# A change to a kernel

A Trainium2 kernel in raw Bass. Each change is traced through the code before it is run; then its result is given, and at the end why.

## The inputs

From the reference program:

~~~python
kernel_name = 'mk_decoder_preln_d1_seqx_r8_5bb291'
~~~

The reference program's inputs, by name, type and shape:

~~~text
x: float32 [8, 256, 128]
ctx_1024: float32 [8, 256, 128]
L0_attn_norm_w: float32 [128]
L0_attn_Wq: float32 [128, 1024]
L0_attn_Wkv: float32 [128, 2048]
L0_attn_Wout: float32 [1024, 128]
L0_attn_Wg: float32 [128, 16]
L0_ffn_Wg: float32 [128, 12]
L0_ffn_Wup: float32 [12, 128, 512]
L0_ffn_bup: float32 [12, 512]
L0_ffn_Wdown: float32 [12, 512, 128]
L0_ffn_bdown: float32 [12, 128]
~~~

## The kernel

This version passes the check below. Parts that the changes do not touch are left out, as marked.

~~~python
from contextlib import ExitStack
import numpy as np
import concourse.bass as bass
from concourse import mybir
F32 = mybir.dt.float32
F32R = mybir.dt.float32r
BF16 = mybir.dt.bfloat16
I32 = mybir.dt.int32
ALU = mybir.AluOpType
ACT = mybir.ActivationFunctionType
AX = mybir.AxisListType
P = 128
B, S, D = 8, 256, 128
T = S // P
NT = B * T
H, DH = 16, 64
PAIRS = H // 2
BLOCKS = 3
RH, RD = 16, 8
HALF = RH * RD * RD // 2
E, HID, TOPK = 12, 512, 3
HC = HID // P
N = B * S
SLOTS = 256
HALVES = SLOTS // P
TILES = (N * TOPK + E * (SLOTS - 1)) // SLOTS
DEPTH = 6
AHEAD = 4
GROUPS = -(-TILES // DEPTH)
TILES = GROUPS * DEPTH
CAP = N + SLOTS
PAD = S + SLOTS
ROWS = E * CAP + SLOTS
ROW = D + 1
SKIP = 1 << 20
FOUT = 4
SCALE = DH ** -0.5
NEG = -3.0e38
FOUND = 3.0e38
LN_EPS = 1e-5
RMS_EPS = float(np.finfo(np.float32).eps)
MAGIC = float(0x5F3759DF)
MAX8 = 8
LGW = E + MAX8
def retention_tables():
    half = RD // 2
    base = (np.arange(0, RD, 2, dtype=np.float32) + np.float32(0.4 * RD)) / np.float32(1.4 * RD)
    pos = np.arange(S, dtype=np.float32)
    scale = base[None, :] ** (pos / np.float32(512.0))[:, None]
    inv = np.float32(1.0) / np.float32(10000.0) ** (np.arange(half, dtype=np.float32) / np.float32(half))
    angle = pos[:, None] * inv[None, :]
    gamma = np.float32(1.0) - np.exp(np.linspace(np.log(1 / 32), np.log(1 / 512), RH)).astype(np.float32)
    decay = gamma.astype(np.float64)[None, :] ** np.arange(S)[:, None]
    sign = np.tile([-1.0, 1.0], half)
    out = []
    for s, g in ((scale, decay), (1.0 / scale, 1.0 / decay)):
        for f, w in ((np.cos(angle), np.ones(RD)), (np.sin(angle), sign)):
            t = np.repeat(f.astype(np.float64) * s, 2, axis=1) * w
            out.append((g[:, :, None] * t[:, None, :]).reshape(S, RH * RD))
    return np.stack(out).reshape(4, T, P, D).transpose(2, 0, 1, 3).astype(np.float32).copy()
def bc(ap, dim, n):
    shape = list(ap.shape)
    return ap.unsqueeze(dim).broadcast_to(shape[:dim] + [n] + shape[dim:])
def decoder(nc, x, ctx, norm_w, wq, wkv, wout, wg, f_wg, f_wup, f_bup, f_wdown, f_bdown, tables, out):
    with ExitStack() as stack:
        def sb(name, shape, dt=F32):
            return stack.enter_context(nc.sbuf_tensor(name, shape, dt))
        def bank(name):
            return stack.enter_context(nc.psum_tensor(name, [P, 512], F32))
        def sem(name):
            return stack.enter_context(nc.semaphore(name))
# ... lines 72 to 104 left out
        xrn = sb("xrn", [P, T, D])
        gexp = sb("gexp", [P, T, H])
        gate1 = sb("gate1", [P, T, H])
        gate = sb("gate", [P, T, H])
# ... lines 109 to 115 left out
        oT = sb("oT", [P, PAIRS, T, P])
# ... lines 117 to 195 left out
        sc = stack.enter_context(nc.psum_tensor("sc", [P, 3, 512], F32))
        zb = bank("zb")
        tb = [bank("tb_a"), bank("tb_b")]
        ob = bank("ob")
        xb = bank("xb")
        ffn_up = [[sc[:, 0, :], sc[:, 2, :]], tb]
        ffn_T = [xb, sc[:, 1, :]]
        FIRST, OTHERS = slice(0, P), slice(P, H * DH)
        def score_bank(w, h):
            return 1 if h else 2 * w
        def score_place(w, h):
            return score_bank(w, h) - w
# ... lines 208 to 217 left out
        stat1 = sem("stat1")
        pe_S, pe_T, pe_PV, pe_Z, pe_XT, pe_G, pe_V, pe_OUT, pe_RET, pe_XN, pe_LG = (
            sem(n) for n in ("pe_S", "pe_T", "pe_PV", "pe_Z", "pe_XT", "pe_G", "pe_V", "pe_OUT",
                             "pe_RET", "pe_XN", "pe_LG"))
        v_nm, v_split, v_xlo, v_rg, v_norm, v_V, v_x1, v_x2, v_xn2, v_ret, v_xc3, v_xn3, v_lg, v_dl, v_xrn, v_chain = (
            sem(n) for n in ("v_nm", "v_split", "v_xlo", "v_rg", "v_norm", "v_V", "v_x1", "v_x2", "v_xn2", "v_ret", "v_xc3", "v_xn3",
                             "v_lg", "v_dl", "v_xrn", "v_chain"))
        a_P, a_PA, a_qk, a_hi_wv, a_PT, a_V, a_xT, a_xN, a_ge, a_xn3T, a_el = (
            sem(n) for n in ("a_P", "a_PA", "a_qk", "a_hi_wv", "a_PT", "a_V", "a_xT", "a_xN", "a_ge", "a_xn3T", "a_el"))
        p_kv, p_q, p_sum, p_ret, p_pack, p_keep, p_cell, p_chain = (
            sem(n) for n in ("p_kv", "p_q", "p_sum", "p_ret", "p_pack", "p_keep", "p_cell", "p_chain"))
# ... lines 229 to 231 left out
        xs = nc.dram_tensor("tokens_by_expert", (ROWS, ROW), F32, kind="Internal").ap()
        ys = nc.dram_tensor("results_by_token", (TOPK * N, D), F32, kind="Internal").ap()
        def at(b, per, k):
            if isinstance(b, tuple):
                return b[0] * per + (b[1] * per + k)
            return b * per + k
        def wait(eng, s, value):
            if not isinstance(value, int) or value > 0:
                eng.wait_ge(s, value)
        def back(b):
            return (b[0], b[1] - 1) if isinstance(b, tuple) else b - 1
        def after(b):
            return (b[0], b[1] + 1) if isinstance(b, tuple) else b + 1
        def tile_of(b, t):
            return (b[0] * T + (b[1] * T + t)) if isinstance(b, tuple) else b * T + t
        def lagged(cur, prev, s, lag):
            b = cur if s >= lag else prev
            if b is None:
                return None
            return b, (s - lag) % PAIRS
# ... lines 252 to 274 left out
            def load(g):
                for u in range(DEPTH):
                    t = (g[0] * DEPTH + (g[1] * DEPTH + u)) if isinstance(g, tuple) else g * DEPTH + u
                    wait(sp, f_y, at(back(g), DEPTH, u + 1) if g != 0 else 0)
                    r = sp.value_load(plan[0:1, 0, bass.ds(t, 1)], min_val=0, max_val=E * CAP)
                    e = sp.value_load(plan[0:1, 1, bass.ds(t, 1)], min_val=0, max_val=E - 1)
                    sp.dma_start(wup_sb[:, u, :], f_wup[bass.ds(e, 1)].rearrange("a p n -> p (a n)")).then_inc(ld_e[u], 16)
                    sp.dma_start(wdn_sb[:, u, :, :], dn_v[bass.ds(e, 1)].rearrange("a p c d -> p (a c) d")).then_inc(ld_e[u], 16)
                    if g == 0 and u == 0:
                        sp.wait_ge(dispatched, (1 + B * T * TOPK) * 16)
                    sp.dma_start(xg[:, u, :, :], xs[bass.ds(r, SLOTS), :].rearrange("(a p) w -> p a w", p=P)).then_inc(ld_e[u], 16)
# ... lines 286 to 302 left out
        def _(pool):
# ... lines 304 to 322 left out
            pool.iota(steps256[:, :], [[SLOTS, N // SLOTS]], base=0, channel_multiplier=0, **exact).then_inc(tables_ready, 1)
            pool.iota(tau[:, :], [[1, TILES]], base=0, channel_multiplier=0, **exact).then_inc(tables_ready, 1)
            pool.iota(result_row[:, :, :], [[P, T], [N, TOPK]], base=0, channel_multiplier=1).then_inc(tables_ready, 1)
            pool.memset(padding[:, :, 0:D], 0.0).then_inc(tables_ready, 1)
            pool.iota(padding[:, :, D:ROW].bitcast(I32), [[0, PAD // P], [0, 1]], base=SKIP, channel_multiplier=0).then_inc(tables_ready, 1)
            pool.affine_select(out=upto[:, :, :], in_=upto[:, :, :], compare_op=ALU.is_ge, fill=0.0, base=0,
                               pattern=[[1, E], [-1, E]], channel_multiplier=0).then_inc(tables_ready, 1)
            pool.wait_ge(tables_ready, 6)
            pool.dma_start(xs[E * CAP:ROWS, :].rearrange("(a p) w -> p a w", p=P), padding[:, 0:SLOTS // P, :]).then_inc(dispatched, 16)
            pool.memset(spare_p[:, :], 0.0).then_inc(p_cell, 1)
            pool.wait_ge(ld_tab, 16)
            pool.wait_ge(v_split, 5)
            LINKS = 3 + 1 + 3
            BASE = 6
            def rotate(b, link0, src, dst, which):
                c, s = tab[:, 2 * which], tab[:, 2 * which + 1]
                def pairs(a):
                    return a.rearrange("p t (n two) -> p t n two", two=2)
                pool.tensor_tensor(kq1[:, :, :], src[:, :, :], c, ALU.mult).then_inc(p_chain, 1)
                for a, o in ((0, 1), (1, 0)):
                    pool.tensor_tensor(pairs(kq2[:, :, :])[:, :, :, a], pairs(src[:, :, :])[:, :, :, o],
                                       pairs(s)[:, :, :, a], ALU.mult).then_inc(p_chain, 1)
                pool.wait_ge(p_chain, at(b, LINKS, BASE + link0 + 3))
                return pool.tensor_tensor(dst[:, :, :], kq1[:, :, :], kq2[:, :, :], ALU.add)
            def outer(b):
                pool.wait_ge(ld_ctx, at(b, 16, 16))
                wait(pool, pe_RET, at(b, 4, 0))
                rotate(b, 0, ctx_b, kt, 1).then_inc(p_chain, 1)
                pool.wait_ge(p_chain, at(b, LINKS, BASE + 4))
                for t in range(T):
                    k = kt[:, t, :].rearrange("p (h d) -> p h d", h=RH)
                    v = ctx_b[:, t, :].rearrange("p (h e) -> p h e", h=RH)
                    o = kv[:, t, :, :].rearrange("p a (h d e) -> p (a h) d e", d=RD, e=RD)
                    ins = pool.tensor_tensor(o, bc(k, 3, RD), bc(v, 2, RD), ALU.mult)
                ins.then_inc(p_kv, 1)
            def retained(b):
                for t in range(T):
                    for half in range(2):
                        pool.wait_ge(v_ret, at(b, 4, 2 * t + half + 1))
                        n = 2 * (2 * t + half)
                        q4, q2 = sum4[:, :, :], sum2[:, :, :]
                        pr = prod[:, half, :].rearrange("p (n d) -> p n d", d=RD)
                        pool.tensor_tensor(q4, pr[:, :, 0:4], pr[:, :, 4:8], ALU.add).then_inc(p_sum, 1)
                        pool.wait_ge(p_sum, at(b, 8, n + 1))
                        pool.tensor_tensor(q2, q4[:, :, 0:2], q4[:, :, 2:4], ALU.add).then_inc(p_sum, 1)
                        pool.wait_ge(p_sum, at(b, 8, n + 2))
                        pool.tensor_tensor(ret[:, t, half * 64:(half + 1) * 64], q2[:, :, 0], q2[:, :, 1], ALU.add).then_inc(p_ret, 1)
            def queries(b):
                pool.wait_ge(v_xn2, at(b, 1, 1))
                rotate(b, 4, xn2, qt, 0).then_inc(p_q, 1)
            def carry(n):
                return pool.tensor_tensor(spare_p[:, n:n + 1], tri[:, 0:1], tri[:, 0:1], ALU.mult)
            def pack(b):
                pool.wait_ge(v_xn3, at(b, 1, 1))
                wait(pool, dispatched, at(b, 16 * T * TOPK, 16))
                carry(0)
                for t in range(T):
                    ins = pool.tensor_copy(packed[:, t, :, 0:D], bc(xn3[:, t, :], 1, TOPK))
                ins.then_inc(p_pack, 1)
            def dispatch(b):
                if b == B - 1:
                    pool.wait_ge(padded, E * 16)
                pool.wait_ge(v_slot, at(b, 1, 1))
                pool.wait_ge(p_pack, at(b, 1, 1))
                carry(1)
                for t in range(T):
                    for k in range(TOPK):
                        pool.indirect_dma_start(
                            out=xs, out_offset=bass.IndirectOffsetOnAxis(ap=slot_i[:, t, k:k + 1], axis=0),
                            in_=packed[:, t, k, :], in_offset=None).then_inc(dispatched, 16)
            def keep(b):
                pool.wait_ge(v_x2, at(b, 1, 1))
                carry(2)
                pool.tensor_copy(x_all[:, bass.ds(tile_of(b, 0), T), :], x2b[:, :, :]).then_inc(p_keep, 1)
            outer(0)
            with pool.Fori(0, B - 1) as i:
                queries((i, 0))
                retained((i, 0))
                keep((i, 0))
                pack((i, 0))
                outer((i, 1))
                dispatch((i, 0))
            queries(B - 1)
            retained(B - 1)
            keep(B - 1)
            pack(B - 1)
            dispatch(B - 1)
            def send(g):
                for u in range(DEPTH):
                    pool.wait_ge(p_cell, at(g, DEPTH, u + 1))
                    pool.wait_ge(f_y, at(g, DEPTH, u + 1))
                    carry(3).then_inc(p_cell, 1)
                    for a in range(HALVES):
                        pool.indirect_dma_start(
                            out=ys, out_offset=bass.IndirectOffsetOnAxis(ap=row_i[:, u, a:a + 1], axis=0),
                            in_=y_sb[:, u, a, :], in_offset=None,
                            bounds_check=TOPK * N - 1, oob_is_err=False).then_inc(scattered[u], 16)
            with pool.Fori(0, GROUPS) as i:
                send((i, 0))
        @block.scalar
        def _(act):
            act.dma_start(wq_sb[:, :], wq).then_inc(ld_wq, 16)
            act.dma_start(normw_sb[:, :], norm_w.rearrange("(p a) -> p a", a=1)).then_inc(ld_n, 16)
            act.dma_start(wg_sb[:, :], wg).then_inc(ld_g, 16)
            def high_q(c):
                act.activation(wqk_hi[:, 0, c], wq_sb[:, c], ACT.Copy, scale=SCALE).then_inc(a_wqk, 1)
            def high_k(c):
                act.activation(wqk_hi[:, 1, c], wkv_sb[:, c], ACT.Copy).then_inc(a_wqk, 1)
            def xT_out(b):
                act.wait_ge(pe_XT, at(b, 1, 1))
                act.activation(xN[:, :], zb[:, S:2 * S], ACT.Copy, scale=normw_sb[:, 0:1])
                act.activation(xN_hi[:, :], zb[:, S:2 * S], ACT.Copy, scale=normw_sb[:, 0:1]).then_inc(a_xN, 1)
            def next_x(b):
                act.wait_ge(v_xlo, at(b, 1, 1))
                if b != 0:
                    act.wait_ge(pe_Z, at(back(b), PAIRS, PAIRS))
                act.activation(xT_hi[:, :], xN_hi[:, :], ACT.Copy)
                act.activation(xT_lo[:, :], xN_lo[:, :], ACT.Copy).then_inc(a_xT, 1)
            def qk_out(b, s):
                act.wait_ge(pe_Z, at(b, PAIRS, s + 1))
                act.activation(qk[:, :, :].rearrange("p h j -> p (h j)"), zb[:, :], ACT.Copy).then_inc(a_qk, 1)
            def probs(b, s):
                act.wait_ge(v_nm, at(b, PAIRS, s + 1))
                w = s % 2
                for h in (1, 0):
                    k, n = score_bank(w, h), score_place(w, h)
                    act.activation(p_sb[:, w, h, 0:P], sc[:, k, S:S + P], ACT.Exp, bias=nmx[:, w, 0, n:n + 1],
                                   accum_out=total[:, w, 0, h:h + 1])
                    act.activation(p_sb[:, w, h, P:3 * P], sc[:, k, 0:S], ACT.Exp, bias=nmx[:, w, 1, n:n + 1],
                                   accum_out=total[:, w, 1, h:h + 1]).then_inc(a_PA if h else a_P, 1)
            def pT_out(b, s):
                act.wait_ge(pe_T, at(b, PAIRS, s + 1))
                wait(act, v_norm, at(b, PAIRS, s - 1))
                for h in range(2):
                    ins = act.activation(pT[:, s % 2, h, :], tb[h][:, :], ACT.Copy)
                ins.then_inc(a_PT, 1)
            def v_out(b, n, src, t, half):
                act.wait_ge(pe_V, at(b, 4, n))
                act.activation(v_sb[:, t, half * 8:half * 8 + 8, 0:DH], src[:, :].rearrange("p (h d) -> p h d", h=8), ACT.Copy).then_inc(a_V, 1)
            def step(cur, prev, nxt, s):
                if cur is not None and s + 1 < PAIRS:
                    qk_out(cur, s + 1)
                elif cur is not None and nxt is not None:
                    qk_out(nxt, 0)
                if prev is not None and s == 7:
                    act.wait_ge(pe_XN, at(prev, 1, 1))
                    act.activation(xn3T[:, :], xb[:, 0:S], ACT.Copy).then_inc(a_xn3T, 1)
                if cur is not None:
                    if s == 7 and nxt is not None:
                        next_x(nxt)
                    if s == 0:
                        act.wait_ge(pe_G, at(cur, 1, 1))
                        act.activation(gexp[:, :, :].rearrange("p t h -> p (t h)"), xb[:, 32:32 + T * H], ACT.Exp, scale=-1.0).then_inc(a_ge, 1)
                    probs(cur, s)
                if (w := lagged(cur, prev, s, 1)) and (cur is not None or s < 1):
                    pT_out(*w)
                if s == 3 and nxt is not None:
                    xT_out(nxt)
                if cur is not None:
                    if s == 1:
                        v_out(cur, 1, xb, 0, 0)
                        v_out(cur, 4, tb[1], 1, 0)
                if prev is not None:
                    if s == 7:
                        act.wait_ge(v_dl, at(prev, 1, 1))
                        act.activation(el[:, :, :], dl[:, :, :], ACT.Exp).then_inc(a_el, 1)
            act.wait_ge(ld_wq, 16)
            high_q(FIRST)
            act.wait_ge(ld_wk, 16)
            high_k(FIRST)
            act.wait_ge(ld_n, 16)
            xT_out(0)
            high_q(OTHERS)
            high_k(OTHERS)
            qk_out(0, 0)
            next_x(0)
            act.wait_ge(ld_wv, 16)
            act.activation(wv_hi[:, :], wkv_sb[:, H * DH:], ACT.Copy).then_inc(a_hi_wv, 1)
            for s in range(PAIRS):
                if s == 4:
                    act.wait_ge(pe_bup, 1)
                    act.activation(bup_sb[:, :, :].rearrange("p e c -> p (e c)"), xb[:, 0:E * HC], ACT.Copy).then_inc(a_bup, 1)
                step(0, None, 1, s)
            with act.Fori(0, B - 2) as i:
                for s in range(PAIRS):
                    step((i, 1), (i, 0), (i, 2), s)
            for s in range(PAIRS):
                step(B - 1, B - 2, None, s)
            for s in range(PAIRS):
                step(None, B - 1, None, s)
            def gelu(g, u):
                act.wait_ge(ld_b[u], at(g, 32, 32))
                for j in range(2):
                    act.wait_ge(f_up, at(g, 2 * DEPTH, 2 * u + j + 1))
                    for m in range(2):
                        n = 2 * j + m
                        ins = act.activation(hT[:, u % 2, n, :], ffn_up[u % 2][j][:, m * SLOTS:(m + 1) * SLOTS],
                                             ACT.Gelu, bias=bup_now[:, u, n:n + 1])
                    ins.then_inc(f_gelu, 1)
            def biases(g, u):
                t = (g[0] * DEPTH + (g[1] * DEPTH + u)) if isinstance(g, tuple) else g * DEPTH + u
                if g != 0:
                    act.wait_ge(f_y, at(back(g), DEPTH, u + 1))
                e = act.value_load(plan[0:1, 1, bass.ds(t, 1)], min_val=0, max_val=E - 1)
                act.dma_start(bup_now[:, u, :], bup_sb[:, bass.ds(e, 1), :].rearrange("p a c -> p (a c)")).then_inc(ld_b[u], 16)
                act.dma_start(bdn_now[:, u, :], f_bdown[bass.ds(e, 1), :].broadcast_to([P, D])).then_inc(ld_b[u], 16)
            def up_high(g, u):
                act.wait_ge(ld_e[u], at(g, 16 * 3, 16 * 3))
                act.activation(wup_hi[:, u % 2, :], wup_sb[:, u, :], ACT.Copy).then_inc(f_w, 1)
            def tiles(g, last):
                for u in range(DEPTH):
                    if u + 1 < DEPTH:
                        up_high(g, u + 1)
                    elif not last:
                        up_high(after(g), 0)
                    gelu(g, u)
                    if u + AHEAD < DEPTH:
                        biases(g, u + AHEAD)
                    elif not last:
                        biases(after(g), u + AHEAD - DEPTH)
            act.wait_ge(v_plan, 1)
            for u in range(AHEAD):
                biases(0, u)
            up_high(0, 0)
            tiles(0, False)
            with act.Fori(0, GROUPS - 2) as i:
                tiles((i, 1), False)
            tiles(GROUPS - 1, True)
        @block.tensor
        def _(pe):
            pe.wait_ge(consts, 1)
            def x_T(b):
                pe.wait_ge(v_xrn, at(b, 1, 1))
                for t in range(T):
                    ins = pe.transpose(zb[:, S + t * P:S + (t + 1) * P], xrn[:, t, :], ident[:, :])
                ins.then_inc(pe_XT, 1)
            def split_product(o, lhs, rhs, last):
                for n, (l, m) in enumerate(((0, 0), (0, 1), (1, 0))):
                    ins = pe.matmul(o, lhs[l], rhs[m], start=(n == 0), stop=(last and n == 2), skip_group_check=True)
                return ins
            def qk_of(b, s, nxt):
                if s == 0:
                    pe.wait_ge(v_xlo, at(b, 1, 1))
                if s == 1:
                    pe.wait_ge(a_xT, at(b, 1, 1))
                if nxt is not None and s == 5:
                    pe.wait_ge(a_xN, at(nxt, 1, 1))
                if b == 0 and s < 2:
                    pe.wait_ge(v_split, 2 * (s + 1))
                wait(pe, a_qk, at(b, PAIRS, s))
                if s == 3:
                    pe.wait_ge(v_V, at(b, 2, 1))
                c = slice(s * P, (s + 1) * P)
                for n in range(2):
                    ins = split_product(zb[:, n * S:(n + 1) * S], (wqk_hi[:, n, c], wqk_lo[:, n, c]),
                                        (xT_hi[:, :], xT_lo[:, :]) if s else (xN_hi[:, :], xN_lo[:, :]), True)
                ins.then_inc(pe_Z, 1)
            def scores(b, s):
                w = s % 2
                wait(pe, a_P, at(b, PAIRS, s - 1))
                if b == 0 and s == 0:
                    pe.wait_ge(consts, 5)
                    pe.wait_ge(consts_v, 4)
                for h in range(2):
                    if h:
                        wait(pe, a_PA, at(b, PAIRS, s))
                    pe.matmul(sc[:, score_bank(w, h), P:P + S].rearrange("p (a j) -> p a j", a=2), ident16[:, :],
                              mask16[:, :, :], start=True, stop=False, skip_group_check=True)
                pe.wait_ge(a_qk, at(b, PAIRS, s + 1))
                for t, o, n in ((1, 0, S), (0, S, P)):
                    for h in range(2):
                        r = slice(h * DH, (h + 1) * DH)
                        ins = pe.matmul(sc[:, score_bank(w, h), o:o + n], qk[r, 0, t * P:(t + 1) * P], qk[r, 1, 0:n],
                                        start=False, stop=(t == 0), skip_group_check=True)
                ins.then_inc(pe_S, 1)
            def turn(b, s):
                pe.wait_ge(a_P, at(b, PAIRS, s + 1))
                wait(pe, a_PT, at(b, PAIRS, s))
                if s == 1:
                    pe.wait_ge(v_V, at(b, 2, 2))
                    pe.wait_ge(a_V, at(b, 2, 2))
                for h in range(2):
                    for k in range(BLOCKS):
                        pe.transpose(tb[h][:, k * P:(k + 1) * P], p_sb[:, s % 2, h, k * P:(k + 1) * P], ident[:, :])
                pe.wait_ge(v_rg, at(b, PAIRS, s + 1))
                for t in range(T):
                    ins = pe.transpose(tb[t][:, BLOCKS * P:], rg[:, s % 2, t, :], ident[:, :])
                ins.then_inc(pe_T, 1)
            def weigh(b, s):
                pe.wait_ge(a_PT, at(b, PAIRS, s + 1))
                wait(pe, v_norm, at(b, PAIRS, s))
                if s == 0:
                    pe.wait_ge(v_V, at(b, 2, 2))
                    pe.wait_ge(a_V, at(b, 2, 2))
                for t in range(T):
                    for h in range(2):
                        ins = pe.matmul(ob[h * DH:(h + 1) * DH, t * P:S], v_sb[:, t, 2 * s + h, :],
                                        pT[:, s % 2, h, t * S:(2 + t) * P], start=(t == 0), stop=(t == 1), skip_group_check=True)
                ins.then_inc(pe_PV, 1)
            def expert_biases():
                pe.wait_ge(ld_wo, 48)
                pe.wait_ge(a_V, 1)
                pe.transpose(xb[:, 0:E * HC], bup_rows[:, :], ident[0:E * HC, 0:E * HC]).then_inc(pe_bup, 1)
            def gates(b, older):
                if older is not None:
                    pe.wait_ge(v_lg, at(older, 1, 1))
                else:
                    pe.wait_ge(ld_g, 16)
                for t in range(T):
                    ins = pe.matmul(xb[:, 32 + t * H:32 + (t + 1) * H], xN[:, t * P:(t + 1) * P], wg_sb[:, :], start=True, stop=True)
                ins.then_inc(pe_G, 1)
            def values(b, prev):
                pe.wait_ge(a_ge, at(b, 1, 1))
                if prev is not None:
                    pe.wait_ge(v_filled, at(prev, 1, 1))
                if b == 0:
                    pe.wait_ge(v_split, 5)
                plan = ((xb, 0, 0), (zb, 1, 1), (tb[0], 0, 1), (tb[1], 1, 0))
                for n, (dst, t, half) in enumerate(plan):
                    if n == 1:
                        pe.wait_ge(a_qk, at(b, PAIRS, 3))
                    if n == 2:
                        pe.wait_ge(a_PT, at(b, PAIRS, 1))
                    c, k = slice(t * P, (t + 1) * P), slice(half * 512, half * 512 + 512)
                    split_product(dst[:, :], (xT_hi[:, c], xT_lo[:, c]), (wv_hi[:, k], wv_lo[:, k]), True).then_inc(pe_V, 1)
            def project(cur, b):
                pe.wait_ge(a_bup, 1)
                if cur is not None:
                    pe.wait_ge(a_V, at(cur, 2, 1))
                else:
                    pe.wait_ge(v_filled, at(b, 1, 1))
                pe.wait_ge(v_norm, at(b, PAIRS, PAIRS))
                for t in range(T):
                    for s in range(PAIRS):
                        ins = pe.matmul(xb[:, t * P:(t + 1) * P], oT[:, s, t, :], wout_sb[:, s, :],
                                        start=(t == 0 and s == 0), stop=(s == PAIRS - 1), skip_group_check=True)
                return ins
            def state(b, t, half):
                n = 2 * t + half
                if n == 0:
                    pe.wait_ge(v_x1, at(b, 1, 1))
                    pe.wait_ge(p_kv, at(b, 1, 1))
                else:
                    pe.wait_ge(v_ret, at(b, 4, n))
                if t:
                    pe.matmul(xb[:, :], ones[:, :], kv[:, 0, half, :], start=True, stop=False)
                pe.matmul(xb[:, :], tri[:, :], kv[:, t, half, :], start=(t == 0), stop=True).then_inc(pe_RET, 1)
            def ffn_in(b):
                pe.wait_ge(v_xc3, at(b, 1, 1))
                pe.wait_ge(v_ret, at(b, 4, 4))
                for t in range(T):
                    ins = pe.transpose(xb[:, t * P:(t + 1) * P], xc3[:, t, :], ident[:, :])
                ins.then_inc(pe_XN, 1)
            def logits(b):
                pe.wait_ge(a_xn3T, at(b, 1, 1))
                for t in range(T):
                    ins = pe.matmul(xb[:, t * E:(t + 1) * E], xn3T[:, t * P:(t + 1) * P], fwg_sb[:, :], start=True, stop=True)
                ins.then_inc(pe_LG, 1)
            def counts(cur, b):
                pe.wait_ge(v_hit, at(b, 1, 1))
                if cur is not None:
                    pe.wait_ge(a_ge, at(cur, 1, 1))
                o = [xb[:, 64 + n * E:64 + (n + 1) * E] for n in range(3)]
                pe.matmul(o[0], tri16[:, :], hit16[:, 0, :], start=True, stop=True)
                pe.matmul(o[1], ones16[:, :], hit16[:, 0, :], start=True, stop=False)
                pe.matmul(o[1], tri16[:, :], hit16[:, 1, :], start=False, stop=True)
                pe.matmul(o[2], ones16[:, :], hit16[:, 0, :], start=True, stop=False)
                pe.matmul(o[2], ones16[:, :], hit16[:, 1, :], start=False, stop=True).then_inc(pe_CNT, 1)
            def step(cur, prev, nxt, older, s):
                if cur is not None:
                    scores(cur, s)
                if prev is not None:
                    if s in (4, 5):
                        state(prev, s - 4, 0)
                if cur is not None and s + 1 < PAIRS:
                    qk_of(cur, s + 1, nxt)
                elif cur is not None and nxt is not None:
                    qk_of(nxt, 0, None)
                if cur is not None and s == 0:
                    gates(cur, older)
                if prev is not None and s == 7:
                    ffn_in(prev)
                if (w := lagged(cur, prev, s, 1)) and (cur is not None or s < 1):
                    turn(*w)
                if prev is not None and s == 2:
                    project(cur, prev).then_inc(pe_OUT, 1)
                if prev is not None and s == 7:
                    logits(prev)
                if (w := lagged(cur, prev, s, 2)) and (cur is not None or s < 2):
                    weigh(*w)
                if s == 3 and nxt is not None:
                    pe.wait_ge(a_qk, at(cur, PAIRS, s + 2))
                    x_T(nxt)
                if cur is not None:
                    if s == 1:
                        values(cur, prev)
                if prev is None and s == 3:
                    expert_biases()
                if prev is not None:
                    if s in (4, 5):
                        state(prev, s - 4, 1)
                if older is not None:
                    counts(cur, older)
            def batch(cur, prev, nxt):
                for s in range(1, PAIRS):
                    step(cur, prev, nxt, None, s)
                step(nxt, cur, None, prev, 0)
            x_T(0)
            qk_of(0, 0, None)
            step(0, None, 1, None, 0)
            batch(0, None, 1)
            with pe.Fori(0, B - 2) as i:
                batch((i, 1), (i, 0), (i, 2))
            batch(B - 1, B - 2, None)
            batch(None, B - 1, None)
            def turn_tokens(g, u):
                pe.wait_ge(ld_e[u], at(g, 16 * 3, 16 * 3))
                wait(pe, f_xg, at(g, DEPTH, u - 1))
                for a in range(HALVES):
                    ins = pe.transpose(ffn_T[u % 2][:, a * P:(a + 1) * P], xg[:, u, a, 0:D], ident[:, :])
                ins.then_inc(f_T, 1)
            def up(g, u):
                pe.wait_ge(f_xg, at(g, DEPTH, u + 1))
                wait(pe, f_gelu, at(g, 2 * DEPTH, 2 * (u - 1)))
                for n in range(HC):
                    c = slice(n * P, (n + 1) * P)
                    ins = split_product(ffn_up[u % 2][n // 2][:, (n % 2) * SLOTS:(n % 2 + 1) * SLOTS],
                                        (wup_hi[:, u % 2, c], wup_lo[:, u % 2, c]),
                                        (xgT_hi[:, u % 2, :], xgT_lo[:, u % 2, :]), True)
                    if n % 2:
                        ins.then_inc(f_up, 1)
            def down(g, u):
                pe.wait_ge(f_gelu, at(g, 2 * DEPTH, 2 * (u + 1)))
                wait(pe, f_y, at(g, DEPTH, u - 1))
                for a in range(HALVES):
                    for n in range(HC):
                        ins = pe.matmul((zb, ob)[u % 2][:, a * D:(a + 1) * D], hT[:, u % 2, n, a * P:(a + 1) * P],
                                        wdn_sb[:, u, n, :], start=(n == 0), stop=(n == HC - 1))
                ins.then_inc(f_dn, 1)
            def tiles(g, first, last):
                for u in range(DEPTH):
                    if u < DEPTH - 1:
                        turn_tokens(g, u + 1)
                    elif not last:
                        turn_tokens(after(g), 0)
                    up(g, u)
                    if u:
                        down(g, u - 1)
                    elif not first:
                        down(back(g), DEPTH - 1)
            turn_tokens(0, 0)
            tiles(0, True, False)
            with pe.Fori(0, GROUPS - 2) as i:
                tiles((i, 1), False, False)
            tiles(GROUPS - 1, False, True)
            down(GROUPS - 1, DEPTH - 1)
        @block.vector
        def _(dve):
            dve.memset(ones[:, :], 1.0).then_inc(consts_v, 1)
            dve.memset(lg[:, :, E:LGW], NEG).then_inc(consts_v, 1)
            dve.memset(pick[:, :, TOPK:MAX8], NEG).then_inc(consts_v, 1)
            dve.memset(ones16[:, :], 1.0).then_inc(consts_v, 1)
            dve.wait_ge(tables_ready, 7)
            dve.tensor_copy(filled[:, :], region[:, :]).then_inc(v_filled, 1)
            def rsqrt(link, out_, val, n):
                y, a, t = nwy[:, 0:n], nwa[:, 0:n], nwt[:, 0:n]
                link(dve.tensor_single_scalar(t.bitcast(I32), val.bitcast(I32), 1, ALU.logical_shift_right))
                link(dve.tensor_scalar(y.bitcast(I32), t.bitcast(I32), -1.0, MAGIC, ALU.mult, ALU.add))
                for k in range(3):
                    link(dve.scalar_tensor_tensor(a, y, -0.5, y, ALU.mult, ALU.mult))
                    link(dve.scalar_tensor_tensor(t, a, 1.0, val, ALU.mult, ALU.mult))
                    link(dve.scalar_tensor_tensor(y if k < 2 else out_, t, 1.5, y, ALU.add, ALU.mult))
            n1 = [0]
            def link1(ins):
                n1[0] += 1
                ins.then_inc(stat1, 1)
                dve.wait_ge(stat1, n1[0])
            def first_stats(a, z):
                for n in range(a, z):
                    ins = dve.bn_stats(st6[:, n, :], x_all[:, n, :])
                return ins
            def first_moments(a, z):
                for n in range(a, z):
                    ins = dve.bn_aggr(mv[:, n, :], st6[:, n, :])
                return ins
            def first_scale(a, z):
                link1(dve.tensor_scalar(ms[:, a:z], mv[:, a:z, 1], 1.0 + RMS_EPS, LN_EPS * RMS_EPS, ALU.mult, ALU.add))
                rsqrt(link1, rs1[:, a:z], ms[:, a:z], z - a)
            dve.wait_ge(ld_x, 16)
            link1(first_stats(0, T))
            link1(first_moments(0, T))
            first_scale(0, T)
            CHAIN = 50
            sent = [0]
            def chain(i=None):
                def link(ins, carry=False):
                    sent[0] += 1
                    ins.then_inc(v_chain, 1)
                    dve.wait_ge(v_chain, sent[0] if i is None else i * CHAIN + sent[0])
                    if carry:
                        dve.memset(spare[:, :], 0.0)
                return link
            def norm_in(b):
                wait(dve, pe_XT, at(b, 1, 0))
                for t in range(T):
                    n = tile_of(b, t)
                    ins = dve.tensor_scalar(xrn[:, t, :], x_all[:, bass.ds(n, 1), :].rearrange("p a d -> p (a d)"),
                                            mv[:, bass.ds(n, 1), 0], rs1[:, bass.ds(n, 1)], ALU.subtract, ALU.mult)
                ins.then_inc(v_xrn, 1)
            def maxima(b, s):
                dve.wait_ge(pe_S, at(b, PAIRS, s + 1))
                w = s % 2
                dve.tensor_reduce(nmx[:, w, 0, :], sc[:, w:w + 2, S:S + P], AX.X, ALU.max, negate=True)
                dve.tensor_reduce(nmx[:, w, 1, :], sc[:, w:w + 2, 0:S], AX.X, ALU.max, negate=True).then_inc(v_nm, 1)
            def x_low(b):
                dve.wait_ge(a_xN, at(b, 1, 1))
                dve.tensor_tensor(xN_lo[:, :], xN[:, :], xN_hi[:, :], ALU.subtract).then_inc(v_xlo, 1)
            def ratio(b, s, link):
                if s == 0:
                    dve.wait_ge(a_ge, at(b, 1, 1))
                    link(dve.tensor_scalar(gate1[:, :, :], gexp[:, :, :], 1.0, None, ALU.add))
                    link(dve.reciprocal(gate[:, :, :], gate1[:, :, :]))
                dve.wait_ge(a_P, at(b, PAIRS, s + 1))
                link(dve.reciprocal(rr[:, :, :], total[:, s % 2, :, :]))
                dve.tensor_tensor(rg[:, s % 2, :, :].rearrange("p t (h d) -> p t h d", h=2), bc(rr[:, :, :], 3, DH),
                                  bc(gate[:, :, 2 * s:2 * s + 2], 3, DH), ALU.mult).then_inc(v_rg, 1)
            def scale_out(b, s):
                dve.wait_ge(pe_PV, at(b, PAIRS, s + 1))
                dve.tensor_tensor(oT[:, s, :, :], ob[:, 0:S].rearrange("p (t i) -> p t i", t=T),
                                  pT[:, s % 2, :, BLOCKS * P:], ALU.mult).then_inc(v_norm, 1)
            def v_out(b, n, src, t, half):
                dve.wait_ge(pe_V, at(b, 4, n))
                dve.tensor_copy(v_sb[:, t, half * 8:half * 8 + 8, 0:DH], src[:, :].rearrange("p (h d) -> p h d", h=8)).then_inc(v_V, 1)
            def centre(link, src, dst):
                for t in range(T):
                    ins = dve.bn_stats(bst[:, t, :], src[:, t, :])
                link(ins, carry=True)
                for t in range(T):
                    ins = dve.bn_aggr(bmv[:, t, :], bst[:, t, :])
                link(ins)
                for t in range(T):
                    ins = dve.tensor_scalar(dst[:, t, :], src[:, t, :], bmv[:, t, 0:1], None, ALU.subtract)
                return ins
            def deviation(link, dst):
                link(dve.tensor_scalar(dst[:, :], bmv[:, :, 1], LN_EPS, None, ALU.add))
                rsqrt(link, dst[:, :], dst[:, :], T)
            def first_residual(b, link):
                dve.wait_ge(pe_OUT, at(b, 1, 1))
                ins = dve.tensor_tensor(x1b[:, :, :], x_all[:, bass.ds(tile_of(b, 0), T), :],
                                        xb[:, 0:S].rearrange("p (t d) -> p t d", t=T), ALU.add)
                ins.then_inc(v_x1, 1)
                dve.wait_ge(v_x1, at(b, 1, 1))
                centre(link, x1b, xn2).then_inc(v_xn2, 1)
            def read_state(b, t, half):
                n = 2 * t + half
                dve.wait_ge(pe_RET, at(b, 4, n + 1))
                if n == 0:
                    dve.wait_ge(p_q, at(b, 1, 1))
                if n >= 2:
                    dve.wait_ge(p_ret, at(b, 4, n - 1))
                q = qt[:, t, half * 64:(half + 1) * 64].rearrange("p (h d) -> p h d", h=8)
                dve.tensor_tensor(prod[:, half, :].rearrange("p (h e d) -> p h e d", h=8, e=RD),
                                  xb[:, :].rearrange("p (h d e) -> p h e d", h=8, d=RD),
                                  bc(q, 2, RD), ALU.mult).then_inc(v_ret, 1)
            def second_residual(b, link):
                dve.wait_ge(p_ret, at(b, 4, 4))
                for t in range(T):
                    ins = dve.scalar_tensor_tensor(x2b[:, t, :], ret[:, t, :], brs[:, t:t + 1], x1b[:, t, :], ALU.mult, ALU.add)
                ins.then_inc(v_x2, 1)
                dve.wait_ge(v_x2, at(b, 1, 1))
                centre(link, x2b, xc3).then_inc(v_xc3, 1)
            def scale_third():
                for t in range(T):
                    ins = dve.tensor_scalar(xn3[:, t, :], xc3[:, t, :], brs3[:, t:t + 1], None, ALU.mult)
                ins.then_inc(v_xn3, 1)
            def route_a(b, link):
                dve.wait_ge(pe_LG, at(b, 1, 1))
                dve.tensor_tensor(lg[:, :, 0:E], xb[:, 0:T * E].rearrange("p (t e) -> p t e", t=T),
                                  bc(brs3[:, :], 2, E), ALU.mult).then_inc(v_lg, 1)
                dve.wait_ge(consts_v, 3)
                dve.wait_ge(v_lg, at(b, 1, 1))
                for t in range(T):
                    ins = dve.max(top[:, t, :], lg[:, t, :])
                link(ins)
                dve.tensor_tensor(dl[:, :, :], lg[:, :, 0:E], bc(top[:, :, 0], 2, E), ALU.subtract).then_inc(v_dl, 1)
            def choose(link):
                link(dve.tensor_copy(pick[:, :, 0:TOPK], top[:, :, 0:TOPK]), carry=True)
                for t in range(T):
                    ins = dve.match_replace(rep[:, t, :], pick[:, t, :], lg[:, t, :], FOUND)
                link(ins)
                dve.tensor_single_scalar(hit16[:, :, :], rep[:, :, 0:E], FOUND, ALU.is_equal).then_inc(v_hit, 1)
                link(dve.tensor_single_scalar(hit[:, :, :], rep[:, :, 0:E], FOUND, ALU.is_equal))
            def route_b(b, link):
                dve.wait_ge(a_el, at(b, 1, 1))
                link(dve.tensor_tensor(hw[:, :, :], hit[:, :, :], el[:, :, :], ALU.mult))
                link(dve.tensor_reduce(es[:, :], hw[:, :, :], AX.X, ALU.add))
                link(dve.reciprocal(er[:, :], es[:, :]))
                dve.tensor_tensor(cwb[:, :, :], hw[:, :, :], bc(er[:, :], 2, E), ALU.mult)
                dve.wait_ge(pe_CNT, at(b, 1, 1))
                link(dve.tensor_tensor(place[:, :, :], xb[:, 64:64 + T * E].rearrange("p (t e) -> p t e", t=T),
                                       bc(filled[:, :], 1, T), ALU.add))
                dve.tensor_tensor(slot1[:, :, :], place[:, :, :], hit[:, :, :], ALU.mult)
                dve.tensor_tensor(filled[:, :], filled[:, :], xb[:, 64 + T * E:64 + 3 * E], ALU.add).then_inc(v_filled, 1)
            def route_c(b, link):
                dve.wait_ge(v_filled, at(b, 1, 2))
# ... lines 928 to 937 left out
                link(dve.tensor_reduce(w3_all[:, bass.ds(tile_of(b, 0), T), :], samew[:, :, :, :], AX.X, ALU.add))
            def step(cur, prev, nxt, older, s, link):
                if (w := lagged(cur, prev, s, 1)) and (cur is not None or s < 1):
                    ratio(*w, link)
                if cur is not None:
                    maxima(cur, s)
                    if s == 4 and nxt is not None:
                        x_low(nxt)
                if older is not None and s == 0:
                    choose(link)
                if older is not None and s == 1:
                    route_b(older, link)
                if prev is not None:
                    if s in (4, 5):
                        read_state(prev, s - 4, 0)
                    if s == 6:
                        second_residual(prev, link)
                    if s == 7:
                        deviation(link, brs3)
                        route_a(prev, link)
                if (cur is not None or prev is not None) and (w := lagged(cur, prev, s, 2)) and (cur is not None or s < 2):
                    scale_out(*w)
                if cur is not None and s == 1:
                    v_out(cur, 2, zb, 1, 1)
                    v_out(cur, 3, tb[0], 0, 1)
                if prev is not None:
                    if s == 3:
                        first_residual(prev, link)
                    if s in (4, 5):
                        read_state(prev, s - 4, 1)
                    if s == 4:
                        deviation(link, brs)
                if older is not None and s == 0:
                    scale_third()
                if older is not None and s == 1:
                    route_c(older, link)
            def batch(cur, prev, nxt, link):
                for s in range(2, PAIRS):
                    step(cur, prev, nxt, None, s, link)
                    if s == 2 and nxt is not None:
                        norm_in(nxt)
                for s in range(2):
                    step(nxt, cur, None, prev, s, link)
            def low_q(c):
                dve.scalar_tensor_tensor(wqk_lo[:, 0, c], wq_sb[:, c], SCALE, wqk_hi[:, 0, c], ALU.mult, ALU.subtract).then_inc(v_split, 1)
            def low_k(c):
                dve.tensor_tensor(wqk_lo[:, 1, c], wkv_sb[:, c], wqk_hi[:, 1, c], ALU.subtract).then_inc(v_split, 1)
# ... lines 985 to 1015 left out
            def linkp(ins):
                fin[0] += 1
                ins.then_inc(v_fin, 1)
                dve.wait_ge(v_fin, fin[0])
            linkp(dve.tensor_tensor(count[:, :], filled[:, :], region[:, :], ALU.subtract))
            M = N // SLOTS
# ... lines 1022 to 1034 left out
            def tokens(g, u):
                dve.wait_ge(f_T, at(g, DEPTH, u + 1))
                turned = ffn_T[u % 2][:, 0:SLOTS]
                dve.tensor_copy(xgT_hi[:, u % 2, :], turned).then_inc(f_hi, 1)
                dve.wait_ge(f_hi, at(g, DEPTH, u + 1))
                dve.tensor_tensor(xgT_lo[:, u % 2, :], turned, xgT_hi[:, u % 2, :], ALU.subtract)
                dve.wait_ge(f_w, at(g, DEPTH, u + 1))
                dve.tensor_tensor(wup_lo[:, u % 2, :], wup_sb[:, u, :], wup_hi[:, u % 2, :], ALU.subtract).then_inc(f_xg, 1)
                if g != 0:
                    dve.wait_ge(scattered[u], at(g, 16 * HALVES, 0))
                dve.tensor_copy(row_i[:, u, :], xg[:, u, :, D].bitcast(I32))
            def results(g, u):
                dve.wait_ge(f_dn, at(g, DEPTH, u + 1))
                dve.tensor_tensor(y_sb[:, u, :, :], (zb, ob)[u % 2][:, 0:HALVES * D].rearrange("p (a d) -> p a d", a=HALVES),
                                  bc(bdn_now[:, u, :], 1, HALVES), ALU.add).then_inc(f_y, 1)
            def tiles(g, first, last):
                for u in range(DEPTH):
                    if u < DEPTH - 1:
                        tokens(g, u + 1)
                    elif not last:
                        tokens(after(g), 0)
                    if u:
                        results(g, u - 1)
                    elif not first:
                        results(back(g), DEPTH - 1)
# ... lines 1060 to 1075 left out
_INS = ['x', 'ctx_1024', 'L0_attn_norm_w', 'L0_attn_Wq', 'L0_attn_Wkv', 'L0_attn_Wout', 'L0_attn_Wg', 'L0_ffn_Wg',
        'L0_ffn_Wup', 'L0_ffn_bup', 'L0_ffn_Wdown', 'L0_ffn_bdown']
def kernel(**inputs):
# ... lines 1079 to 1085 left out
    for name, a in arrays.items():
        args.append(nc.dram_tensor(name, a.shape, mybir.dt.from_np(a.dtype), kind="ExternalInput").ap())
    args.append(nc.dram_tensor("out_0", (B, S, D), F32, kind="ExternalOutput").ap())
# ... lines 1089 to 1092 left out
~~~

## The check

Each version is built for the chip and then run in the instruction-level simulator with its race detector on. The run must end, and the outputs must be finite and agree with the reference within bounds. A version can fail by a data race, a semaphore race, a deadlock, NaN or inf, wrong values, a read of memory that it has not written, or a refusal by the build. The simulator fills memory that was never written with NaN and refuses most reads of bytes that still belong to an earlier tile.

## Change 1, to the kernel above

~~~diff
--- before.py
+++ after.py
@@ -460,20 +460,20 @@
                 act.wait_ge(pe_V, at(b, 4, n))
                 act.activation(v_sb[:, t, half * 8:half * 8 + 8, 0:DH], src[:, :].rearrange("p (h d) -> p h d", h=8), ACT.Copy).then_inc(a_V, 1)
             def step(cur, prev, nxt, s):
+                if cur is not None:
+                    if s == 7 and nxt is not None:
+                        next_x(nxt)
+                    probs(cur, s)
                 if cur is not None and s + 1 < PAIRS:
                     qk_out(cur, s + 1)
                 elif cur is not None and nxt is not None:
                     qk_out(nxt, 0)
+                if cur is not None and s == 0:
+                    act.wait_ge(pe_G, at(cur, 1, 1))
+                    act.activation(gexp[:, :, :].rearrange("p t h -> p (t h)"), xb[:, 32:32 + T * H], ACT.Exp, scale=-1.0).then_inc(a_ge, 1)
                 if prev is not None and s == 7:
                     act.wait_ge(pe_XN, at(prev, 1, 1))
                     act.activation(xn3T[:, :], xb[:, 0:S], ACT.Copy).then_inc(a_xn3T, 1)
-                if cur is not None:
-                    if s == 7 and nxt is not None:
-                        next_x(nxt)
-                    if s == 0:
-                        act.wait_ge(pe_G, at(cur, 1, 1))
-                        act.activation(gexp[:, :, :].rearrange("p t h -> p (t h)"), xb[:, 32:32 + T * H], ACT.Exp, scale=-1.0).then_inc(a_ge, 1)
-                    probs(cur, s)
                 if (w := lagged(cur, prev, s, 1)) and (cur is not None or s < 1):
                     pT_out(*w)
                 if s == 3 and nxt is not None:
@@ -691,6 +691,8 @@
             def step(cur, prev, nxt, older, s):
                 if cur is not None:
                     scores(cur, s)
+                if (w := lagged(cur, prev, s, 2)) and (cur is not None or s < 2):
+                    weigh(*w)
                 if prev is not None:
                     if s in (4, 5):
                         state(prev, s - 4, 0)
@@ -708,8 +710,6 @@
                     project(cur, prev).then_inc(pe_OUT, 1)
                 if prev is not None and s == 7:
                     logits(prev)
-                if (w := lagged(cur, prev, s, 2)) and (cur is not None or s < 2):
-                    weigh(*w)
                 if s == 3 and nxt is not None:
                     pe.wait_ge(a_qk, at(cur, PAIRS, s + 2))
                     x_T(nxt)
~~~

### Trace

1. Hunks in order.
 - ACT `step`, first part: `next_x(nxt)` (s == 7; xT_hi, xT_lo, a_xT) and `probs(cur, s)` (sc, p_sb, total, a_P, a_PA) now precede `qk_out` (zb, qk, a_qk).
 - ACT `step`, second part: the gexp activation (xb, pe_G, a_ge) now follows `probs` and `qk_out`. The xn3T copy follows `probs`.
 - PE `step`: `weigh` (ob, v_sb, pT, pe_PV) moves from after `logits` to just behind `scores`, ahead of `state`, `qk_of`, `turn` and `project`.

2. Can `probs(cur, s)` before `qk_out(cur, s + 1)` close a cycle? `probs` waits v_nm = 8b+s+1, from `maxima(s)`, which waits pe_S = 8b+s+1. `scores(s)` waits a_qk = 8b+s+1, which is `qk_out(s)` in ACT step s-1. For s = 0 it is `qk_out(nxt, 0)` in the previous step 7. PE `qk_of(s+1)` waits the same count. For batch 1, s = 3: v_nm 12, pe_S 12, a_qk 12, all available before `qk_out(4)` raises a_qk to 13. No cycle.

3. Does `next_x` at s = 7 wait on something now behind it? It needs v_xlo (DVE step 4) and pe_Z = 8(cur+1), from `qk_of(cur, 7)` in PE step 6. That PE step needs a_qk = 8cur+7, given by `qk_out(6)` in ACT step 5. `qk_of(nxt, 0)` reads xN_hi and xN_lo, not xT. The earlier `values` reads of xT complete before pe_Z = 8(cur+1), because matmuls complete in program order. Closed.

4. The later a_ge: PE `gates` sits in step 0 and waits v_lg(older), from DVE step 7. The consumers are `ratio(b, 0)` in DVE step 1, `values` in PE step 1 and `counts` at the end of PE step 0. `maxima(cur, 0)` in DVE step 0 needs no a_ge, so `probs(cur, 0)` is released first. xn3T at s = 7 waits pe_XN from `ffn_in`, and `logits` waits a_xn3T; neither feeds `probs(7)`. The bank xb still passes through the same semaphores.

5. `values` in step 1: n == 1 waits a_qk 8b+3, from `qk_out(2)` in ACT step 1. That comes after `probs(1)`, and `maxima(1)` precedes DVE's `v_out` waits. n == 2 waits a_PT 8b+1, after `turn(0)`. These resolve.

6. Moved `weigh` at step s handles pair s-2. It waits a_PT = 8b+s-1 (`pT_out(s-2)`, ACT step s-1) and v_norm = 8b+s-2 (`scale_out(s-3)`, DVE step s-1). At s = 2 it also waits v_V and a_V = 2b+2, from step 1. All come from earlier steps, so it does not hang. At the tail, `weigh(6)` and `weigh(7)` run in steps 0 and 1, before `project` in step 2.

7. What did the old place of `weigh` order? In step 2 with cur = 1, prev = 0, the old PE order was `project(1, 0)` and then `weigh(1, 0)`. The pe_PV increment then came after every read in `project`, since the Trainium skill's tensor-engine page says MATMULs start and complete in program order. The new order is `scores`, `weigh(1, 0)`, `qk_of(1, 3)`, `turn(1, 1)`, `project(1, 0)`.

8. `project` reads `oT[:, s, t, :]` for all eight s of batch 0. oT is `sb("oT", [P, PAIRS, T, P])`, one copy with no batch index. DVE `scale_out(1, 0)` does `dve.wait_ge(pe_PV, ...)` for 8+0+1 = 9, then writes `oT[:, 0, :, :]`. pe_PV reaches 9 at `weigh(1, 0)`, now ahead of `project`.

9. Does another wait hold that write back? DVE step 2 runs `ratio(1, 1)` (a_P 10), `maxima(1, 2)` (pe_S 11, from `scores`, also ahead of `project`), then `scale_out`. The wait on pe_OUT is in `first_residual`, step 3, later on DVE. `project` waits v_norm 8, already met; it protects the batch 0 writes only. Nothing orders the write to oT pair 0 against the PE read at (t=0, s=0) or (t=1, s=0).

10. Other pairs: `scale_out(1, 1)` in DVE step 3 waits pe_PV 10, from `weigh` in PE step 3, behind `project`. Only pair 0 is exposed, for cur = 1 through 7. pT reuse remains covered by v_norm, and ob by its own v_norm wait.

11. Ranking: the waits in the printed code resolve, so a hang is not expected. The unordered oT write against `project`'s read is present on every schedule from cur = 1. The same overlap could give wrong values, since batch 1 data may enter batch 0's projection, but a race detector meets the unordered pair first. The forecast is a data race on oT.

Verdict before the run: it fails with a data race (chance of passing: 4 in 100).

### Result

The version failed with a data race.

~~~text
RaceCondition: Single-core race (core 0)
WRITE(oT) without proper synchronization with prior op READ(oT) which is PE instruction #288, but this WRITE is only synchronized with PE instructions through #273.
Prior Instruction I-2343 :  PE Matmult wait:S[v_norm]>=R[PE_tmp_2233] out=[dt.float32@xb_set:[[512, 128], [1, 128]]] in=[dt.float32@wout_sb_set:[[1024, 128], [1, 128]], dt.float32@oT_set:[[2048, 128], [1, 128]]] start_tensor_calc=True stop_tensor_calc=False tile_size=(128, 128) tile_position=(0, 0) 
Current Instruction I-3757 : DVE TensorTensor wait:S[pe_PV]>=R[DVE_tmp_3754] out=[dt.float32@oT_set:[[2048, 128], [1, 256]]] in=[dt.float32@ob_set:[[512, 128], [1, 256]], dt.float32@pT_set+384:[[2048, 128], [512, 2], [1, 128]]] op=AluOpType.mult  update:S[v_norm]++1
~~~

## Trying a fix

Steps 7 to 9 found it: READ(oT), PE #288, is the first `project` matmul, start_tensor_calc=True; the DVE WRITE is `scale_out`, whose pe_PV wait reaches only #273, the early `weigh`. A repair must put `project` ahead of that increment; its waits allow this.

~~~diff
--- before.py
+++ after.py
@@ -692,4 +692,6 @@
                 if cur is not None:
                     scores(cur, s)
+                if prev is not None and s == 2:
+                    project(cur, prev).then_inc(pe_OUT, 1)
                 if (w := lagged(cur, prev, s, 2)) and (cur is not None or s < 2):
                     weigh(*w)
@@ -707,6 +709,4 @@
                 if (w := lagged(cur, prev, s, 1)) and (cur is not None or s < 1):
                     turn(*w)
-                if prev is not None and s == 2:
-                    project(cur, prev).then_inc(pe_OUT, 1)
                 if prev is not None and s == 7:
                     logits(prev)
~~~

The pe_PV increment of pair 0 again follows every oT read of `project`, while `weigh` stays ahead of `qk_of` and `turn`. In step 2 `weigh` already needs the same v_norm count and a larger a_V count, and a_bup dates from batch 0, so no cycle appears. The v_norm wait also covers the DVE reads of xb in `route_b`. The remaining risk is a second race hidden in the reordered ACT `step`; a recount of its waits found none. Chance of passing: 88 in 100.

The patched version passed the check.

The simulator reported no race with `project` ahead of `weigh` in step 2; the patched version was not run on a chip. The patch cures the fault. In step 2, with both batches present, `weigh` stands behind `project` instead of just behind `scores`, and `qk_of` and `turn` now queue behind `project` too. In the tail, where `cur` is None, step 2 runs no `weigh`, so the forecast's comparison of waits applies only before it. The forecast's "must" is too strict: a wait on `pe_OUT` ahead of `scale_out` on DVE would order the write behind `project` as well (not run).

## Why change 1 failed

A write to a reused buffer is safe only if every read of the old contents is ordered before it. Here the reader and the writer are on different engines, so some wait ahead of the write must count an increment that follows the last read, directly or through a chain of waits. `first_residual` waits on `pe_OUT` too late to help. Before the change the later place of `weigh` gave that order. Engines run in parallel and synchronize only through semaphores (the Trainium skill's architecture page), so a chip could project batch 1 data into batch 0 (not run).

The trace in hindsight. Steps 7 to 9 decided it, and step 10 rightly narrowed the exposure to pair 0. The patched version keeps the ACT reorder and the early `weigh`, so the hang doubts of steps 2 to 6 are settled for the simulator. Wrong values, raised in step 11, would be a consequence of the same overlap, which the patched version does not have; the failing run reported only the race. The calls of DVE's `batch` are not printed, so the steps that place DVE work took its order from the printed `step` and `batch`.

To carry over. When an instruction that carries a semaphore increment moves earlier on its engine, list every read and write it jumps over. Then check whether work behind a wait on that increment overwrites the bytes read, or touches the bytes written (in PSUM, for another engine, touches the same bank and quadrant of either at all), with no other wait to order it. A buffer without a batch index is a common case.
